# A change to a kernel

A Trainium2 kernel in raw Bass for eight cores. Each change is traced through the code before it is run; then its result is given, and at the end why.

## The inputs

The reference program's inputs, by name, type and shape, before any split over the cores:

~~~text
L0_attn_a_x: float32 [2, 1024, 128]
L0_attn_a_Wq: float32 [128, 128]
L0_attn_a_Wk: float32 [128, 128]
L0_attn_a_Wv: float32 [128, 128]
L0_attn_a_Wo: float32 [128, 128]
L0_attn_a_lq1: float32 [8]
L0_attn_a_lk1: float32 [8]
L0_attn_a_lq2: float32 [8]
L0_attn_a_lk2: float32 [8]
L0_attn_b_Wq: float32 [128, 128]
L0_attn_b_Wk: float32 [128, 128]
L0_attn_b_Wv: float32 [128, 128]
L0_attn_b_Wo: float32 [128, 128]
L0_attn_b_omega: float32 [128, 64]
L0_attn_b_W1: float32 [128, 512]
L0_attn_b_b1: float32 [512]
L0_attn_b_W2: float32 [512, 128]
L0_attn_b_b2: float32 [128]
L0_attn_b_gamma: float32 [128]
L0_attn_b_beta: float32 [128]
L0_ffn_router_w: float32 [128, 8]
L0_ffn_router_b: float32 [8]
L0_ffn_expert_w: float32 [8, 128, 128]
L0_ffn_expert_b: float32 [8, 128]
~~~

## The kernel

This version passes the check below. Parts that the changes do not touch are left out, as marked.

~~~python
import math
from contextlib import ExitStack
import concourse.bass as bass
from concourse import mybir
ISSUE = (
    "AAAAAAAATAAAAA",
    "BABABTBAAPABAABPA",
    "BABAPAPABTPTABHBAABP",
    "BAABPABPABABAPABA",
    "BPABAPABHBPTAABPABH",
    "BAPBAPBAPABABAPBAABPBAABPABHBTPBAABPBAA",
    "BPBAPBAPABABAPBAABPBABAABPBTABHABPBAA",
    "BPBABABAABPBAABPBAPABABPBPTBPBHBP",
    "BDBPBPWBPPBBPBHPBPBPBXPBBRBPBGPP")
DD_AT, WO_AT, X_AT, ROUTER_AT, GATE_AT = 1, 2, 4, 4, 4
RES_D, NORM_AT, GATE_D = 1, 2, 4
SCALE_AFTER = ((), (), (), (), (0, 1), (2, 3, 4), (5,), ())
T_P, KV_P = (9, 12, 16, 18), (10, 14, 17, 20)
PR_P, ST_P = (12, 17, 18, 21, 21), (20, 21, 21, 20, 22, 22)
COPY_A, SCALE_A, EXP_A = (9, 12, 16, 19), (10, 14, 16, 20), (13, 17, 20, 21, 21)
STATS_D, NORM_D = (4, 9, 13, 16), (6, 9, 14, 17)
VA_D, RM_D = (9, 12, 16, 18), (11, 16, 18, 20, 21)
LAST_POS = 24
WEIGH_D = 0
BUSY_START = 14
BUSY_LATER, BUSY_T, BUSY_LATER_X = 13, 3, 2
BUSY_P = (4, 2, 5, 1, 0, 2, 2, 0)
BUSY_NORM2, BUSY_HT, BUSY_OWN, BUSY_OWN_X = 10, 0, 6, 3
CORES = 8
P = 128
BATCHES, S, D = 2, 1024, 128
TB = S // P
QUARTERS = CORES // BATCHES
OWN = TB // QUARTERS
OWN0 = TB - OWN
WO = OWN * P
GT = 4
NG = TB // GT
W5 = GT * P
HEADS = 8
HD = D // HEADS // 2
VD = 2 * HD
PAIR = 2
NPAIR = HEADS // PAIR
HALF = P // 2
TERMS = 6
PITCH = HEADS
CLEARED = 7
MROW = TERMS
PARTS = 3
ROWLEN = 2 * PARTS * PAIR * GT
TWO_ONES = 1.0 + 0x3F80 * 2.0 ** -23
LAMBDA_INIT = 0.8 - 0.6 * math.exp(-0.3 * 6)
ATT_EPS = 1e-5
HEAD_GAIN = 1.0 - LAMBDA_INIT
LN_EPS = 1e-5
SCORE_SCALE = HD ** -0.5
OPERAND_BOUND = 4.0e18
MASKED = -3.0e38
ESLOTS = 6
B_BANKS = (4, 5, 7)
PV_BANK, LAST_BANK = 6, 7
NE = 8
EH = NE // 2
RING = 2
LH, LD, LM = 2, 64, 128
PAIRS = TB // 2
FEAT_EPS = 1e-6
FEAT_SCALE = 1.0 / math.sqrt(LM)
LN2_EPS = 1e6
VW = 96
FF = 512
FC = FF // P
HID_BANKS = (1, 2, 3, 5)
Y_BANKS = (4, 7)
fp32 = mybir.dt.float32
bf16 = mybir.dt.bfloat16
ALU = mybir.AluOpType
ACT = mybir.ActivationFunctionType
AX = mybir.AxisListType
STEPS = [(pair, 1) for pair in range(NPAIR)] + [(pair, 0) for pair in range(NPAIR)]
LAST = len(STEPS) - 1
STEP_TILES = {0: range(GT, TB), 1: range(GT)}
def at_once(width):
    return ((0, 1),) if 2 * width <= W5 else ((0,), (1,))
GROUPS = []
for s, (_, half) in enumerate(STEPS):
    for i in reversed(STEP_TILES[half]):
        if half == 0:
            GROUPS += [(s, i, heads, 0, W5) for heads in at_once(W5)]
        k0 = W5 if half == 0 else 0
        GROUPS += [(s, i, heads, k0, P * (i + 1)) for heads in at_once(P * (i + 1) - k0)]
ROWS, ITEMS = [], []
for s, (_, half) in enumerate(STEPS):
    keys = STEP_TILES[half][-1] + 1
    for kt in range(keys):
        width = min(W5, P * (keys - kt))
        ROWS.append((s, kt, width))
        ITEMS += [(len(ROWS) - 1, heads) for heads in at_once(width)]
def groups_to(s):
    return sum(group[0] <= s for group in GROUPS)
def rows_to(s):
    return sum(row[0] <= s for row in ROWS)
def items_to(row):
    return sum(item[0] <= row for item in ITEMS)
def diagonal(row):
    s, kt, _ = ROWS[row]
    return kt in STEP_TILES[STEPS[s][1]]
def diagonal_row(s):
    return min(row for row in range(len(ROWS)) if ROWS[row][0] == s and diagonal(row))
def diagonals_to(row):
    return sum(diagonal(r) for r in range(row + 1))
ORDER, RING_AT, seen = [], {}, {}
for kind in "".join(ISSUE):
    n = seen.get(kind, 0)
    seen[kind] = n + 1
    ORDER.append((kind, n))
    if kind in "ATH":
        RING_AT[kind, n] = len(RING_AT)
def hybrid_kernel(nc, x_d, pick_d, wqT_d, wkT_d, wvT_d, woT_d, lam_d, bwq_d, bwk_d, bwv_d, bwo_d, omT_d,
                  w1_d, b1_d, w2_d, b2_d, gam_d, bet_d, rw_d, rb_d, ew_d, eb_d, out_d):
    ctx = ExitStack()
    with ctx:
        def sb(name, shape, dt=fp32):
            return ctx.enter_context(nc.sbuf_tensor(name, shape, dt))
        def sem(name):
            return ctx.enter_context(nc.semaphore(name))
        X = sb("X", [P, TB, D])
        arena = sb("arena", [P, 15360])
        E = sb("E", [P, ESLOTS, 2 * PAIR, W5])
        Qop = sb("Qop", [P, NG, HEADS, W5], bf16)
        Kop = sb("Kop", [P, NG, HEADS, W5], bf16)
        Vu = sb("Vu", [P, HEADS, TB, 32])
        NP = sb("NP", [P, len(STEPS), 2, 2, PAIR, GT])
        NM = sb("NM", [P, len(STEPS), 2, PAIR, GT])
        MR = sb("MR", [P, 2, PAIR, GT])
        M3 = sb("M3", [P, len(STEPS), 2, PARTS, PAIR, GT], bf16)
        MT = sb("MT", [ROWLEN, len(STEPS), P], bf16)
        ident = sb("ident", [P, P])
        identb = sb("identb", [P, P], bf16)
        tri_rows = sb("tri_rows", [P, 2, P], bf16)
        tri_keys = sb("tri_keys", [P, 2, HALF], bf16)
        zero_c = sb("zero_c", [P, 1])
        maskT = sb("maskT", [P, P])
        half_c = sb("half_c", [P, TB])
        cpick = sb("cpick", [P, QUARTERS + TB])
        own = cpick[:, 0:QUARTERS]
        before = cpick[:, QUARTERS:QUARTERS + TB]
        wT = sb("wT", [P, 4, D])
        lamv = sb("lamv", [P, 4, HD])
        lamw = sb("lamw", [P, 2, HD])
        lams = sb("lams", [P, 4])
        st = sb("st", [P, TB, 6])
        mv = sb("mv", [P, TB, 2])
        rstd = sb("rstd", [P, TB])
        ve = sb("ve", [P, TB])
        rw = sb("rw", [P, NE])
        rb = sb("rb", [P, NE])
        ew = sb("ew", [P, NE, D])
        ebf = sb("ebf", [NE, D])
        ebr = sb("ebr", [NE, D])
        ebp = sb("ebp", [NE, PARTS, D], bf16)
        eb = sb("eb", [PARTS, NE * D], bf16)
        ones3 = sb("ones3", [PARTS, P], bf16)
        rev = sb("rev", [P, NE])
        bw = sb("bw", [P, 4, D])
        om = sb("om", [P, LH, LM])
        w1 = sb("w1", [P, FF])
        b1 = sb("b1", [P, FC])
        w2 = sb("w2", [P, FC, D])
        b2 = sb("b2", [P, D])
        hsum = sb("hsum", [P, LH])
        pick = sb("pick", [P, 2 * PAIR * (VD + 1)])
        gam = sb("gam", [P, 1])
        bet = sb("bet", [P, 1])
        ps = ctx.enter_context(nc.psum_tensor("ps", [P, 8, W5], fp32))
        def view(big, at, shape):
            n = 1
            for k in shape:
                n *= k
            flat = big[:, at:at + n]
            if len(shape) == 1:
                return flat
            names = "abcd"[:len(shape)]
            return flat.rearrange("p (" + " ".join(names) + ") -> p " + " ".join(names),
                                  **{c: k for c, k in zip(names[1:], shape[1:])})
        Ef = E[:, :, :, :].rearrange("p a b c -> p (a b c)")
        XN = view(arena, 0, [TB, D])
        XT = view(arena, 1024, [S])
        QS = view(arena, 2048, [2, S])
        QR = view(arena, 4096, [2, S])
        QP = view(arena, 6144, [3 * S]).bitcast(bf16).rearrange("p (q t s) -> p q t s", q=2, t=PARTS)
        OT = view(arena, 9216, [2, W5])
        TT = view(arena, 11264, [GT * PAIR * 2, VD])
        SQ = view(arena, 11520, [GT * PAIR, VD])
        RL = view(arena, 11648, [GT * PAIR * 2])
        MS = view(arena, 11664, [len(STEPS), GT * PAIR])
        MV = view(arena, 11728, [len(STEPS), GT * PAIR])
        MI = view(arena, 11792, [len(STEPS), GT * PAIR])
        DD = view(arena, 0, [TB, D])
        OTT = view(arena, 14336, [S])
        FXN = view(arena, 2048, [TB, D])
        FXT = view(arena, 4096, [S])
        EO = view(arena, 6144, [RING, NE, D])
        ES = view(arena, 8192, [RING, D])
        PK = view(arena, 8448, [OWN, D])
        LG = sb("LG", [P, NG, GT, NE])
        LE = sb("LE", [P, NG, GT, NE])
        MX = sb("MX", [P, 5, NG, GT])
        WG = sb("WG", [P, NG, GT, NE])
        BX = view(arena, 0, [TB, D])
        BXT = view(arena, 1024, [S])
        KT = view(arena, 12288, [S])
        KSQ = view(arena, 13312, [S])
        QT = view(arena, 2048, [WO])
        QSQ = view(arena, 2304, [WO])
        EK = view(Ef, 0, [TB, LH, LM])
        EQ = view(Ef, 2048, [OWN, LH, LM])
        KP = view(Ef, 2560, [TB, LH, LM])
        QKPT = view(Ef, 4608, [2, OWN, LH, P])
        VA = sb("VA", [P, TB, LH, VW])
        ST = sb("ST", [P, OWN, LH, VW])
        AM = sb("AM", [P, OWN, LH, P])
        AO = view(Ef, 5632, [OWN, D])
        AOT = view(Ef, 5888, [WO])
        H2 = view(Ef, 6144, [OWN, D])
        HT = view(Ef, 6400, [WO])
        HID = view(Ef, 6656, [FC, WO])
        NN = sb("NN", [P, TB + OWN, LH])
        RM = sb("RM", [P, TB + OWN, LH])
        DN = sb("DN", [P, OWN, LH])
# ... lines 232 to 261 left out
        s_ldq = sem("first_q_operands_loaded")
        s_m = [sem(f"maxima_placed_{s}") for s in range(len(STEPS))]
        s_a = sem("score_group_ready")
        s_ring = sem("score_buffer_read")
# ... lines 266 to 287 left out
        s_x1 = sem("residual_updated")
        ffn = [dict((n, sem(f"ffn{k}_{n}")) for n in (
            "var", "rstd", "xn", "xt", "xte", "lg", "sub", "exp", "w", "e", "m", "sum", "x")) for k in range(2)]
        la = dict((n, sem(f"la_{n}")) for n in (
# ... lines 292 to 296 left out
        MOE = [(NG, GT, 0, (0, 4), (1, 5), WEIGH_D), (1, OWN, OWN0, (6,), (5,), EH)]
        LA_A, LA_B = (6, 4, 6, 4, 6), (7, 5, 7, 5, 7)
        HT_BANKS, WO_BANKS = (2, 4), (3, 5)
        PART_TERMS = ((slice(0, 5, 2), slice(1, 6, 4), slice(3, 4)), (slice(1, 4), slice(4, 6), slice(0, 1)))
        PART_ORDER = [(part, qk) for part in range(PARTS) for qk in (1, 0)]
        def load_operands(queue, n, qk, part, done=None):
            for t in range(TERMS)[PART_TERMS[qk][part]]:
                queue.dma_start((Qop, Kop)[qk][t:P:PITCH, n, :, :],
                                QP[:, qk, part, n * W5:(n + 1) * W5]).then_inc(done or s_ld[n], 16)
        def by_tile(heads):
            return heads.rearrange("p (t x) e -> p t x e", x=PAIR)
        def map_heads(h):
            return TT.rearrange("p (t x h) e -> p t x h e", t=GT, x=PAIR)[:, :, :, h, :]
        def head_roots(k):
            return MI[:, k, :].rearrange("p (t x o) -> p t x o", t=GT, o=1).broadcast_to([P, GT, PAIR, VD])
        def step_heads(k):
            pair, half = STEPS[k]
            tiles = STEP_TILES[half]
            width = PAIR * VD
            return DD[:, tiles[0]:tiles[-1] + 1, pair * width:(pair + 1) * width].rearrange("p t (x e) -> p t x e", x=PAIR)
        @block.sync
        def _(sp):
# ... lines 319 to 335 left out
            def place_maxima(s):
                pair, half = STEPS[s]
                sp.wait_ge(s_ring, RING_AT["T", s] + 1)
                for h in range(2):
                    r0 = HALF * h + MROW
                    sp.dma_start(Qop[r0:r0 + PARTS * PITCH:PITCH, 1 - half, PAIR * pair:PAIR * (pair + 1), :
                                     ].rearrange("k w (t q) -> k (w t) q", t=GT),
                                 MT[ROWLEN // 2 * h:ROWLEN // 2 * (h + 1), s, :]).then_inc(s_m[s], 16)
            for n in range(NG):
                sp.wait_ge(s_clear[n], 2)
                for part, qk in PART_ORDER:
                    if n == 0 and qk == 0:
                        continue
                    sp.wait_ge(s_cut[n][qk], (2, 4, 5)[part])
                    load_operands(sp, n, qk, part)
            for s in range(len(STEPS)):
                place_maxima(s)
            ov = out_d.rearrange("(t p) d -> p t d", p=P)
            for c in range(OWN):
                sp.wait_ge(ffn[1]["x"], c + 1)
                sp.dma_start(ov[:, c, :], X[:, OWN0 + c, :]).then_inc(s_out, 16)
            sp.wait_ge(s_out, 16 * OWN)
        @block.gpsimd
        def _(pool):
            chain = [0]
            def link(ins):
                chain[0] += 1
                ins.then_inc(s_pool, 1)
                pool.wait_ge(s_pool, chain[0])
# ... lines 365 to 372 left out
            def rsqrt(out, var, tmp, eps, done):
                link(pool.tensor_scalar(tmp, var, 1.0, eps, ALU.mult, ALU.add))
                pool.tensor_tensor(out, tmp, half_c[:, 0:1].broadcast_to(tmp.shape), ALU.pow).then_inc(done, 1)
            def layer_rstd(sems, g, tiles, eps=LN_EPS, var="var", done="rstd"):
                r = slice(tiles[0], tiles[-1] + 1)
                pool.wait_ge(sems[var], g + 1)
                rsqrt(rstd[:, r], mv[:, r, 1], ve[:, r], eps, sems[done])
            pool.wait_ge(s_cst, 2)
            for g in range(NG):
                layer_rstd({"var": s_var, "rstd": s_rstd}, g, range(g * GT, (g + 1) * GT))
            pool.tensor_copy(identb[:, :], ident[:, :]).then_inc(s_oz, 1)
            link(pool.memset(tri_rows[:, :, :], 0.0))
# ... lines 385 to 413 left out
            def split(s):
                _, half = STEPS[s]
                if half == 0:
                    pool.wait_ge(s_comb, sum(1 - hf for _, hf in STEPS[:s + 1]))
                else:
                    pool.wait_ge(s_ring, RING_AT["A", groups_to(s) - 1] + 1)
# ... lines 420 to 425 left out
                pool.wait_ge(s_sstep, s * 3 + 1)
                pool.tensor_tensor(rem, src, part[0], ALU.subtract).then_inc(s_sstep, 1)
                pool.wait_ge(s_sstep, s * 3 + 2)
                pool.tensor_copy(part[1], rem).then_inc(s_sstep, 1)
                pool.wait_ge(s_sstep, s * 3 + 3)
                pool.tensor_tensor(part[2], rem, part[1], ALU.subtract).then_inc(s_split, 1)
            def mask(row):
                _, kt, _ = ROWS[row]
                q0 = P * (kt % GT)
                pool.wait_ge(s_exp, 2 * items_to(row))
                diag = E[:, row % ESLOTS, :, q0:q0 + P]
                pool.affine_select(out=diag, in_=diag, compare_op=ALU.is_ge, fill=0.0, base=0,
                                   pattern=[[0, 2 * PAIR], [1, P]], channel_multiplier=-1).then_inc(s_mask, 1)
            def early_loads():
                pool.dma_start(rw[:, :], rw_d).then_inc(s_rw, 16)
                pool.memset(om[:, :, :], 0.0).then_inc(s_omz, 1)
                pool.wait_ge(s_omz, 1)
                for h in range(LH):
                    pool.dma_start(om[h * LD:(h + 1) * LD, h, :], omT_d).then_inc(s_om, 16)
                link(pool.memset(ones3[:, :], 1.0))
                pool.wait_ge(s_ebl, 16)
                link(pool.tensor_copy(ebp[:, 0, :], ebf[:, :]))
                link(pool.tensor_tensor(ebr[:, :], ebf[:, :], ebp[:, 0, :], ALU.subtract))
                link(pool.tensor_copy(ebp[:, 1, :], ebr[:, :]))
                link(pool.tensor_tensor(ebp[:, 2, :], ebr[:, :], ebp[:, 1, :], ALU.subtract))
            early_loads()
            def late_constants():
                for k in range(PARTS):
                    pool.dma_start(eb[k:k + 1, :].rearrange("o (e d) -> o e d", e=NE), ebp[:, k, :]).then_inc(s_ebd, 16)
                link(pool.memset(hsum[:, :], 0.0))
                for h in range(LH):
                    link(pool.memset(hsum[h * LD:(h + 1) * LD, h:h + 1], 0.5))
                for e in range(NE):
                    last = pool.memset(rev[:, e:e + 1], float(NE - e))
                last.then_inc(s_cst, 1)
                link(pool.memset(VA[:, :, :, LD + 1:VW], 0.0))
                pool.wait_ge(s_w2, 16 * 13)
                pool.tensor_copy(VA[:, :, :, LD:LD + 1],
                                 before.rearrange("p (t h o) -> p t h o", h=1, o=1).broadcast_to([P, TB, LH, 1])
                                 ).then_inc(la["vz"], 1)
            late_constants()
            def add_heads(k):
                pool.wait_ge(s_ring, RING_AT["H", k] + 1)
                pool.tensor_tensor(step_heads(k), map_heads(0), map_heads(1), ALU.add).then_inc(s_add, 1)
                pool.wait_ge(s_add, k + 1)
                if k:
                    pool.wait_ge(s_hs, k)
                pool.tensor_tensor(by_tile(SQ), step_heads(k), step_heads(k), ALU.mult).then_inc(s_sq, 1)
            def root(k):
                pool.wait_ge(s_mv, k + 1)
                pool.tensor_tensor(MI[:, k, :], MV[:, k, :], half_c[:, :], ALU.pow).then_inc(s_root, 1)
            def scale_heads(k):
                pool.wait_ge(s_hs, k + 1)
                pool.tensor_scalar(MV[:, k, :], MS[:, k, :], HEAD_GAIN ** -2 / VD, HEAD_GAIN ** -2 * ATT_EPS,
                                   ALU.mult, ALU.add).then_inc(s_mv, 1)
                root(k)
                pool.wait_ge(s_root, k + 1)
                pool.tensor_tensor(step_heads(k), step_heads(k), head_roots(k), ALU.mult).then_inc(s_hn, 1)
            for kind, n in ORDER:
                if kind == "A" and n + 1 == groups_to(GROUPS[n][0]):
                    split(GROUPS[n][0])
                if kind == "B":
                    row = ITEMS[n][0]
                    s = ROWS[row][0]
                    if n + 1 == items_to(row) and diagonal(row):
                        if row == diagonal_row(LAST):
                            scale_heads(LAST - 1)
                            layer_rstd(ffn[0], 0, range(0, GT))
                        mask(row)
                        if row + 1 == rows_to(s):
                            for k in SCALE_AFTER[s]:
                                scale_heads(k)
                if kind == "H":
                    add_heads(n)
            root(LAST)
            layer_rstd(ffn[0], 1, range(GT, TB))
            def features(t):
                pool.wait_ge(la["ex"], 4 * (t // 2 + 1))
                pool.tensor_scalar(KP[:, t, :, :].rearrange("p a b -> p (a b)"),
                                   EK[:, t, :, :].rearrange("p a b -> p (a b)"), FEAT_SCALE, FEAT_EPS,
                                   ALU.mult, ALU.add).then_inc(la["kp"], 1)
            def root_pair(p):
                layer_rstd(la, p, range(2 * p, 2 * p + 2))
            for p in range(PAIRS - 1):
                root_pair(p)
            features(0)
            features(1)
            root_pair(PAIRS - 1)
            for t in range(2, TB - 2):
                features(t)
            features(TB - 2)
            layer_rstd(la, 0, range(OWN0, TB), LN2_EPS, "var2", "rstd2")
            layer_rstd(ffn[1], 0, range(OWN0, TB))
        @block.scalar
        def _(act):
            act.dma_start(X[:, GT:TB, :], x_d.rearrange("(t p) d -> p t d", p=P)[:, GT:TB, :]).then_inc(s_x[1], 16)
            act.wait_ge(s_zero, 1)
            act.copy(Qop[:, 1, :, :].bitcast(fp32),
                     zero_c[:, :].rearrange("p (a b) -> p a b", a=1).broadcast_to([P, HEADS, W5 // 2])
                     ).then_inc(s_clear[1], 1)
            for g in range(NG):
                act.wait_ge(s_xt, g + 1)
                act.copy(XT[:, g * W5:(g + 1) * W5], ps[:, g, :]).then_inc(s_xte, 1)
            for n in range(NG):
                cols = slice(n * W5, (n + 1) * W5)
                for part, src in ((0, QS), (1, QR)):
                    for qk in (1, 0):
                        act.wait_ge(s_cut[n][qk], 2 * part + 1)
                        act.copy(QP[:, qk, part, cols], src[:, qk, cols]).then_inc(s_cut[n][qk], 1)
            for g in range(NG):
                act.wait_ge(s_vp, g + 1)
                src = ps[:, 6 + g, :].rearrange("p (t h d) -> p h t d", t=GT, h=HEADS)
                dst = Vu[:, :, g * GT:(g + 1) * GT, 0:VD]
                for h in range(HEADS):
                    last = act.copy(dst[:, h, :, :], src[:, h, :, :])
                last.then_inc(s_ve, 1)
            act.wait_ge(s_lsum, 1)
            act.activation(lams[:, 2:4], lams[:, 0:2], ACT.Exp).then_inc(s_act, 1)
            def exp_item(m):
                row, heads = ITEMS[m]
                width = ROWS[row][2]
                if row >= ESLOTS:
                    act.wait_ge(s_pv, row - ESLOTS + 1)
                for h in range(2):
                    c = 2 * m + h
                    act.wait_ge(s_b, c + 1)
                    src = ps[:, B_BANKS[c % len(B_BANKS)], 0:len(heads) * width]
                    dst = E[:, row % ESLOTS, 2 * heads[0] + h:2 * heads[-1] + h + 1:2, W5 - width:W5]
                    act.activation(dst, src.rearrange("p (x q) -> p x q", x=len(heads)), ACT.Exp, scale=SCORE_SCALE
                                   ).then_inc(s_exp, 1)
            def store_outputs(s):
                act.wait_ge(s_pv, rows_to(s))
                if s >= 2:
                    act.wait_ge(s_hp, s - 1)
                act.copy(OT[:, s % 2, :], ps[:, PV_BANK, :]).then_inc(s_pve, 1)
            def copy_heads(g):
                act.wait_ge(s_oT2, g + 1)
                act.copy(OTT[:, g * W5:(g + 1) * W5], ps[:, HT_BANKS[g], :]).then_inc(s_oT2e, 1)
            def copy_x(k, g):
                _, gt, t0, xbanks, _, _ = MOE[k]
                act.wait_ge(ffn[k]["xt"], g + 1)
                c0 = (t0 + g * gt) * P
                act.copy(FXT[:, c0:c0 + gt * P], ps[:, xbanks[g], 0:gt * P]).then_inc(ffn[k]["xte"], 1)
            def gate_exp(k, g):
                gt = MOE[k][1]
                act.wait_ge(ffn[k]["sub"], g + 1)
                act.activation(LE[:, g, 0:gt, :], LG[:, g, 0:gt, :], ACT.Exp).then_inc(ffn[k]["exp"], 1)
            for kind, n in ORDER:
                if kind == "B":
                    exp_item(n)
                if kind == "P" and n + 1 == rows_to(ROWS[n][0]):
                    store_outputs(ROWS[n][0])
                if kind == "D":
                    copy_heads(0)
# ... lines 580 to 583 left out
            def copy_pair(p):
                act.wait_ge(la["xt"], p + 1)
                act.copy(BXT[:, p * WO:(p + 1) * WO], ps[:, LA_A[p], 0:WO]).then_inc(la["xte"], 1)
            def scale_pair(p):
                act.wait_ge(la["qk"], p + 1)
                src = ps[:, LA_B[p], 0:WO]
                act.activation(KT[:, p * WO:(p + 1) * WO], src, ACT.Copy, scale=LD ** -0.25)
                act.activation(KSQ[:, p * WO:(p + 1) * WO], src, ACT.Square, scale=LD ** -0.25).then_inc(la["qke"], 1)
                if p == PAIRS - 1:
                    act.activation(QT, ps[:, LA_B[p], WO:W5], ACT.Copy, scale=LD ** -0.25)
                    act.activation(QSQ, ps[:, LA_B[p], WO:W5], ACT.Square, scale=LD ** -0.25).then_inc(la["qke"], 1)
            def exp_pair(p):
                act.wait_ge(la["rm"], p + 1)
                for k in range(2):
                    for h in range(LH):
                        at = (k * LH + h) * LM
                        dst = EK[:, 2 * p + k, h, :] if p < PAIRS else EQ[:, k, h, :]
                        act.activation(dst, ps[:, LA_A[p], at:at + LM], ACT.Exp,
                                       bias=RM[:, 2 * p + k, h:h + 1]).then_inc(la["ex"], 1)
            def pairs_act(at):
                for p in range(PAIRS + 1):
                    if p < PAIRS and at == COPY_A[p]:
                        copy_pair(p)
                    if p < PAIRS and at == SCALE_A[p]:
                        scale_pair(p)
                    if at == EXP_A[p]:
                        exp_pair(p)
            def ffn_act(k):
                f = ffn[k]
                ng, gt, t0, xbanks, lbanks, de = MOE[k]
                def weigh(n):
# ... lines 615 to 629 left out
                for n in range(ng * gt):
                    if ng > 1 and n == DD_AT:
                        copy_heads(1)
                    if ng > 1 and n == X_AT:
                        copy_x(k, 1)
                    if ng > 1 and n == GATE_AT:
                        gate_exp(k, 1)
                    if k == 0:
# ... lines 638 to 658 left out
        def _(pe):
            def transposes(bank, srcs, done):
                for k, src in enumerate(srcs):
                    last = pe.transpose(ps[:, bank, k * P:(k + 1) * P], src, ident[:, :])
                last.then_inc(done, 1)
# ... lines 664 to 683 left out
            def buffer(kind, n):
                at = RING_AT[kind, n]
                if at >= 2:
                    pe.wait_ge(s_ring, at - 1)
                return 2 * (at % 2)
            def score_group(n):
                s, i, heads, k0, k1 = GROUPS[n]
                pair, half = STEPS[s]
                width = k1 - k0
                if n == 0:
                    pe.wait_ge(s_oz, CLEARED)
                    pe.wait_ge(s_ld[0], 16 * TERMS)
                    pe.wait_ge(s_ldq, 16 * TERMS)
                if half == 0 and GROUPS[n - 1][0] != s:
                    pe.wait_ge(s_ld[1], 16 * 2 * TERMS)
                first = buffer("A", n)
                diag = k1 == P * (i + 1)
                for j, x in enumerate(heads):
                    for h in range(2):
                        r = slice(HALF * h, HALF * (h + 1))
                        last = pe.matmul(ps[:, first + h, j * width:(j + 1) * width],
                                         Qop[r, i // GT, PAIR * pair + x, i % GT * P:(i % GT + 1) * P],
                                         Kop[r, k0 // W5, PAIR * pair + x, 0:width], start=True, stop=not diag)
                    for k in range(2 * diag):
                        for h in range(2):
# ... lines 709 to 713 left out
            def score_item(m):
                row, heads = ITEMS[m]
                s, kt, width = ROWS[row]
                pair, half = STEPS[s]
                if m == 0:
                    for qk in (1, 0):
                        pe.wait_ge(s_cut[1][qk], 1)
                    pe.wait_ge(s_ve, NG)
                if m == 0 or ROWS[ITEMS[m - 1][0]][0] != s:
                    pe.wait_ge(s_m[s], 32)
                if 2 * m >= len(B_BANKS) - 1:
                    pe.wait_ge(s_exp, 2 * m + 2 - len(B_BANKS))
                for j, x in enumerate(heads):
                    for h in range(2):
                        r = slice(HALF * h, HALF * (h + 1))
                        last = pe.matmul(ps[:, B_BANKS[(2 * m + h) % len(B_BANKS)], j * width:(j + 1) * width],
                                         Kop[r, kt // GT, PAIR * pair + x, kt % GT * P:(kt % GT + 1) * P],
                                         Qop[r, 1 - half, PAIR * pair + x, W5 - width:W5], start=True, stop=True)
                        if x == heads[-1]:
                            last.then_inc(s_b, 1)
            def outputs(row):
                s, kt, width = ROWS[row]
                pe.wait_ge(s_exp, 2 * items_to(row))
                if diagonal(row):
                    pe.wait_ge(s_mask, diagonals_to(row))
                if kt == 0 and s:
                    pe.wait_ge(s_pve, s)
                if row == 0:
                    pe.wait_ge(s_vone, 1)
                done = row + 1 == rows_to(s)
                for x in range(PAIR):
                    for h in range(2):
                        col = 32 * (2 * x + h)
                        last = pe.matmul(ps[col:col + 32, PV_BANK, W5 - width:W5],
                                         Vu[:, PAIR * STEPS[s][0] + x, kt, :],
                                         E[:, row % ESLOTS, 2 * x + h, W5 - width:W5], start=kt == 0, stop=done)
                last.then_inc(s_pv, 1)
            def transpose_maxima(s):
                pe.wait_ge(s_split, s + 1)
                pe.transpose(ps[0:ROWLEN, buffer("T", s), 0:P // 2].bitcast(bf16),
                             M3[:, s, :, :, :, :].rearrange("p a b c d -> p (a b c d)"), identb[:, :]).then_inc(s_mt, 1)
            def head_products(k, bank):
                pe.wait_ge(s_pve, k + 1)
                if k == 0:
                    pe.wait_ge(s_lamr, 1)
                for q in range(GT):
                    last = pe.matmul(ps[:, bank, q * 2 * PAIR * (VD + 1):(q + 1) * 2 * PAIR * (VD + 1)],
                                     OT[:, k % 2, q * P:(q + 1) * P], pick[:, :], start=True, stop=True)
                last.then_inc(s_hp, 1)
            def keep_busy(bank, n):
                for _ in range(n):
                    pe.matmul(ps[:, bank, :], identb[:, :], Kop[:, 0, 0, :], start=True, stop=True)
            def transpose_heads(g, k):
                pe.wait_ge(s_hn, k + 1)
                transposes(HT_BANKS[g], [DD[:, g * GT + j, :] for j in range(GT)], s_oT2)
            def project_heads(g):
                pe.wait_ge(s_oT2e, g + 1)
                for k in range(GT):
                    t = g * GT + k
                    last = pe.matmul(ps[:, WO_BANKS[g], k * P:(k + 1) * P], OTT[:, t * P:(t + 1) * P], wT[:, 3, :],
                                     start=True, stop=True)
                last.then_inc(s_wo, 1)
            def head_x(k, g):
                _, gt, t0, xbanks, _, _ = MOE[k]
                pe.wait_ge(ffn[k]["xn"], g + 1)
                transposes(xbanks[g], [FXN[:, t0 + g * gt + j, :] for j in range(gt)], ffn[k]["xt"])
            def head_router(k, g):
                _, gt, t0, _, lbanks, _ = MOE[k]
                pe.wait_ge(ffn[k]["xte"], g + 1)
                for j in range(gt):
                    t = t0 + g * gt + j
                    last = pe.matmul(ps[:, lbanks[g], j * NE:(j + 1) * NE], FXT[:, t * P:(t + 1) * P],
                                     rw[:, :], start=True, stop=True)
                last.then_inc(ffn[k]["lg"], 1)
            def biases(k, n):
                first, de = 2 * (n % RING), MOE[k][5]
                if n >= RING:
                    act_done = (NE - de) // EH * (n - RING + 1)
                    pe.wait_ge(ffn[k]["m"], act_done)
                    if de:
                        pe.wait_ge(ffn[k]["sum"], n - RING + 1)
                elif k == 0:
                    pe.wait_ge(*((ffn[k]["sub"], 1), (s_x1, 1))[n])
                for b in range(2):
                    pe.matmul(ps[:, first + b, :], ones3[:, :], eb[:, b * W5:(b + 1) * W5], start=True, stop=False)
            def experts(k, n, banks=range(2)):
                t, first = MOE[k][2] + n, 2 * (n % RING)
                for b in banks:
                    pe.matmul(ps[:, first + b, :], FXT[:, t * P:(t + 1) * P],
                              ew[:, b * EH:(b + 1) * EH, :].rearrange("p e d -> p (e d)"), start=False, stop=True
                              ).then_inc(ffn[k]["e"], 1)
            for kind, n in ORDER:
                if kind == "A":
                    score_group(n)
                if kind == "T":
                    transpose_maxima(n)
                if kind == "B":
                    score_item(n)
                if kind == "P":
                    outputs(n)
                if kind == "H":
                    head_products(n, buffer("H", n))
                if kind == "D":
                    pe.wait_ge(s_ring, RING_AT["H", LAST - 2] + 1)
                    transpose_heads(0, GT - 1)
                if kind == "W":
                    project_heads(0)
                if kind == "X":
                    pe.wait_ge(s_w2, 16 * 13)
                    pe.wait_ge(s_rw, 16)
                    pe.wait_ge(s_ring, RING_AT["H", LAST - 1] + 1)
                    head_x(0, 0)
                if kind == "R":
                    head_router(0, 0)
                    pe.wait_ge(s_ebd, 48)
            biases(0, 0)
            experts(0, 0, range(1))
            def transpose_pair(p):
                pe.wait_ge(la["xn"], p + 1)
                if p >= 2:
                    pe.wait_ge(la["ex"], 4 * (p - 1))
                transposes(LA_A[p], [BX[:, 2 * p + j, :] for j in range(2)], la["xt"])
            def project_pair(p):
                pe.wait_ge(*((s_ht, 1), (ffn[0]["sub"], NG), (la["nn"], 1), (la["nn"], 2))[p])
                pe.wait_ge(la["xte"], p + 1)
                bxt = BXT[:, p * WO:(p + 1) * WO]
                last = pe.matmul(ps[:, LA_B[p], 0:WO], bw[:, 1, :], bxt, start=True, stop=True)
                if p == PAIRS - 1:
                    last = pe.matmul(ps[:, LA_B[p], WO:W5], bw[:, 0, :], bxt, start=True, stop=True)
                last.then_inc(la["qk"], 1)
                for k in range(2):
                    last = pe.matmul(ps[:, LA_A[p], WO + k * P:WO + (k + 1) * P], bxt[:, k * P:(k + 1) * P], bw[:, 2, :],
                                     start=True, stop=True)
                last.then_inc(la["v"], 1)
            def feature_products(p):
                kt, ksq = (KT, KSQ) if p < PAIRS else (QT, QSQ)
                at = 2 * p if p < PAIRS else 0
                pe.wait_ge(la["qke"], p + 1 if p < PAIRS - 1 else PAIRS + 1)
                if p == PAIRS:
                    pe.wait_ge(la["nn"], PAIRS - 1)
                for k in range(2):
                    last = pe.matmul(ps[:, LA_B[p], LH * k:LH * (k + 1)], ksq[:, (at + k) * P:(at + k + 1) * P], hsum[:, :],
                                     start=True, stop=True)
                last.then_inc(la["nt"], 1)
                pe.wait_ge(la["ve"], min(p + 1, PAIRS))
                if p == PAIRS:
                    pe.wait_ge(la["ex"], 4 * (PAIRS - 1))
                for k in range(2):
                    last = pe.matmul(ps[:, LA_A[p], k * LH * LM:(k + 1) * LH * LM],
                                     kt[:, (at + k) * P:(at + k + 1) * P],
                                     om[:, :, :].rearrange("p a b -> p (a b)"), start=True, stop=True)
                last.then_inc(la["pr"], 1)
            def state_products(t):
                pe.wait_ge(la["kp"], t + 1)
                if t == 0:
                    pe.wait_ge(ffn[0]["m"], (NE - MOE[0][-1]) // EH * TB)
                    pe.wait_ge(ffn[0]["sum"], TB)
                at = 0 if t < OWN0 else VW
                for h in range(LH):
                    last = pe.matmul(ps[:, h, at:at + VW], KP[:, t, h, :], VA[:, t, h, :],
                                     start=t in (0, OWN0), stop=t >= OWN0 - 1)
                if t == OWN0:
                    last.then_inc(la["st"], 1)
            def pairs_pe(at):
                for p in range(PAIRS + 1):
                    if p < PAIRS and at == T_P[p]:
                        transpose_pair(p)
                    if p < PAIRS and at == KV_P[p]:
                        project_pair(p)
                    if at == PR_P[p]:
                        feature_products(p)
                for t in range(OWN0):
                    if at == ST_P[t]:
                        state_products(t)
            def ffn_pe(k):
                f = ffn[k]
                ng, gt, t0, xbanks, lbanks, de = MOE[k]
                if k == 0:
                    pe.wait_ge(s_exp, 2 * len(ITEMS))
                    head_products(LAST, LAST_BANK)
                    experts(0, 0, range(1, 2))
                    biases(0, 1)
# ... lines 896 to 903 left out
                for n in range(ng * gt):
                    if k == 0:
                        if n == DD_AT:
                            transpose_heads(1, LAST)
                        if n == WO_AT:
                            project_heads(1)
# ... lines 910 to 923 left out
                if k == 0:
                    for at in range(2 * TB, LAST_POS):
                        if at == 2 * TB:
                            pe.wait_ge(f["m"], (NE - de) // EH * (TB - 1))
                        keep_busy(0 if at <= min(ST_P) else 3, BUSY_P[at - 2 * TB])
                        pairs_pe(at)
            pe.wait_ge(s_cst, 3)
# ... lines 931 to 976 left out
        def _(dve):
            chain = [0]
            def fence(ins):
                chain[0] += 1
                ins.then_inc(s_dve, 1)
                dve.wait_ge(s_dve, chain[0])
            def stats(tiles, src, done):
                for t in tiles:
                    last = dve.bn_stats(st[:, t, :], src(t))
                fence(last)
                for t in tiles:
                    last = dve.bn_aggr(mv[:, t, :], st[:, t, :])
                last.then_inc(done, 1)
            def normalise(tiles, dst, src, done):
                for t in tiles:
                    last = dve.tensor_scalar(dst(t), src(t), mv[:, t, 0:1], rstd[:, t:t + 1], ALU.subtract, ALU.mult)
                last.then_inc(done, 1)
            def tiles_of(g):
                return range(g * GT, (g + 1) * GT)
            dve.memset(Qop[:, 0, :, :].bitcast(fp32), 0.0).then_inc(s_clear[0], 1)
            for g in range(NG):
# ... lines 998 to 1008 left out
            for n in range(NG):
                cols = slice(n * W5, (n + 1) * W5)
                for qk in (1, 0):
                    dve.wait_ge(s_qk, 2 * n + 2 - qk)
                    dve.tensor_scalar(QS[:, qk, cols], ps[:, 2 + 2 * n + 1 - qk, :], OPERAND_BOUND, -OPERAND_BOUND,
                                      ALU.min, ALU.max).then_inc(s_cut[n][qk], 1)
                for qk in (1, 0):
                    dve.wait_ge(s_cut[n][qk], 2)
# ... lines 1017 to 1022 left out
            def lambdas():
                dve.wait_ge(s_act, 1)
                fence(dve.tensor_tensor(lams[:, 0:1], lams[:, 3:4], lams[:, 2:3], ALU.subtract))
                fence(dve.tensor_scalar(lams[:, 1:2], lams[:, 0:1], 1.0, -LAMBDA_INIT, ALU.mult, ALU.add))
                dve.wait_ge(s_pick, 2 * PAIR)
                second = pick[:, :].rearrange("p (x h e) -> p x h e", x=PAIR, h=2)[:, :, 1, 0:VD]
                dve.tensor_scalar(second, second, lams[:, 1:2], None, ALU.mult).then_inc(s_lamr, 1)
            def maximum(n):
                s, i, heads, k0, k1 = GROUPS[n]
                half = STEPS[s][1]
                first = 2 * (RING_AT["A", n] % 2)
                dve.wait_ge(s_a, n + 1)
                to = NP[:, s, 0 if k1 == W5 else 1] if half == 0 else NM[:, s]
                dve.tensor_reduce(to[:, :, heads[0]:heads[-1] + 1, i % GT],
                                  ps[:, first:first + 2, 0:len(heads) * (k1 - k0)].rearrange(
                                      "p h (x w) -> p h x w", x=len(heads)),
                                  AX.X, ALU.max, negate=True).then_inc(s_ring, 1)
                if half == 0 and n + 1 == groups_to(s):
                    dve.wait_ge(s_ring, RING_AT["A", n] + 1)
                    dve.tensor_tensor(NM[:, s, :, :, :], NP[:, s, 0], NP[:, s, 1], ALU.min).then_inc(s_comb, 1)
            def store_maxima(s):
                dve.wait_ge(s_mt, s + 1)
                dve.tensor_copy(MT[:, s, :], ps[0:ROWLEN, 2 * (RING_AT["T", s] % 2), 0:P // 2].bitcast(bf16)
                                ).then_inc(s_ring, 1)
            def products(bank):
                return ps[:, bank, 0:GT * PAIR * 2 * (VD + 1)].rearrange("p (g e) -> p g e", e=VD + 1)
            def invert_sums(k, bank):
                dve.wait_ge(s_hp, k + 1)
                dve.reciprocal(RL, products(bank)[:, :, VD]).then_inc(s_hq, 1)
            def divide(k, bank, done):
                dve.wait_ge(s_hq, k + 1)
                if k:
                    dve.wait_ge(s_add, k)
                dve.tensor_tensor(TT, products(bank)[:, :, 0:VD],
                                  RL.rearrange("p (g o) -> p g o", o=1).broadcast_to([P, GT * PAIR * 2, VD]),
                                  ALU.mult).then_inc(done, 1)
            def sum_squares(k):
                dve.wait_ge(s_sq, k + 1)
                dve.tensor_reduce(MS[:, k, :], SQ, AX.X, ALU.add).then_inc(s_hs, 1)
            def end_head(k, bank):
                invert_sums(k, bank)
                divide(k, bank, s_ht)
                dve.wait_ge(s_ht, 1)
                dve.tensor_tensor(step_heads(k), map_heads(0), map_heads(1), ALU.add).then_inc(s_add, 1)
                dve.wait_ge(s_add, k + 1)
                dve.tensor_tensor(by_tile(SQ), step_heads(k), step_heads(k), ALU.mult).then_inc(s_sq, 1)
                sum_squares(k)
                dve.wait_ge(s_hs, k + 1)
                dve.tensor_scalar(MV[:, k, :], MS[:, k, :], HEAD_GAIN ** -2 / VD, HEAD_GAIN ** -2 * ATT_EPS,
                                  ALU.mult, ALU.add).then_inc(s_mv, 1)
            def scale_head(k):
                dve.wait_ge(s_root, k + 1)
                dve.tensor_tensor(step_heads(k), step_heads(k), head_roots(k), ALU.mult).then_inc(s_hn, 1)
            waiting = []
            for kind, n in ORDER:
# ... lines 1078 to 1081 left out
                if kind in "AT":
                    for k in waiting:
                        sum_squares(k)
                    waiting = []
                if kind == "T" and n == 0:
                    lambdas()
                if kind == "H":
# ... lines 1089 to 1095 left out
            def residual(g):
                dve.wait_ge(s_wo, g + 1)
                xg = X[:, g * GT:(g + 1) * GT, :].rearrange("p a b -> p (a b)")
                dve.tensor_tensor(xg, ps[:, WO_BANKS[g], :], xg, ALU.add).then_inc(s_x1, 1)
            def pick_own():
                dve.wait_ge(s_x1, NG)
                mine = X[:, OWN0:TB, :]
                fence(dve.scalar_tensor_tensor(out=mine, in0=mine, scalar=own[:, 3:4], in1=PK, op0=ALU.mult, op1=ALU.add))
                fence(dve.scalar_tensor_tensor(out=mine, in0=X[:, 2 * OWN:3 * OWN, :], scalar=own[:, 2:3], in1=mine,
                                               op0=ALU.mult, op1=ALU.add))
            def ffn_dve(k, before_logits, pairs_dve):
                f = ffn[k]
                ng, gt, t0, xbanks, lbanks, de = MOE[k]
                def b4(a):
                    return a.rearrange("p (t o) -> p t o", o=1).broadcast_to([P, gt, NE])
                def logits(g):
                    dve.wait_ge(f["lg"], g + 1)
                    src = ps[:, lbanks[g], 0:gt * NE].rearrange("p (t e) -> p t e", t=gt)
                    lg = LG[:, g, 0:gt, :]
                    fence(dve.tensor_tensor(lg, src, rb[:, :].rearrange("p (o e) -> p o e", o=1).broadcast_to([P, gt, NE]),
                                            ALU.add))
                    fence(dve.tensor_reduce(MX[:, 0, g, 0:gt], lg, AX.X, ALU.max))
                    dve.tensor_tensor(lg, lg, b4(MX[:, 0, g, 0:gt]), ALU.subtract).then_inc(f["sub"], 1)
# ... lines 1119 to 1132 left out
                def weigh(n):
                    g, j = n // gt, n % gt
                    dve.wait_ge(f["w"], g + 1)
                    dve.wait_ge(f["e"], 2 * n + 1)
                    fence(dve.tensor_tensor(
                        EO[:, n % RING, 0:de, :], ps[:, 2 * (n % RING), :].rearrange("p (e d) -> p e d", e=EH),
                        WG[:, g, j, 0:de].rearrange("p (e o) -> p e o", o=1).broadcast_to([P, de, D]), ALU.mult))
                def combine(n):
                    g, j, t = n // gt, n % gt, t0 + n
                    eo = EO[:, n % RING, :, :]
                    dve.wait_ge(f["m"], (NE - de) // EH * (n + 1))
                    dve.tensor_reduce(ES[:, n % RING, :], eo.rearrange("p e d -> p d e"), AX.X, ALU.add).then_inc(f["sum"], 1)
                    dve.wait_ge(f["sum"], n + 1)
                    dve.tensor_tensor(X[:, t, :], ES[:, n % RING, :], X[:, t, :], ALU.add).then_inc(f["x"], 1)
# ... lines 1147 to 1149 left out
                if k == 0:
                    end_head(LAST, LAST_BANK)
                    scale_head(LAST)
                if de:
                    for n in range(RING):
# ... lines 1155 to 1167 left out
            def norm_ffn(k, g, tiles):
                f = ffn[k]
                dve.wait_ge(f["var"], g + 1)
                dve.wait_ge(f["rstd"], g + 1)
                normalise(tiles, lambda t: FXN[:, t, :], lambda t: X[:, t, :], f["xn"])
            def start_first():
                dve.wait_ge(s_w2, 16 * 13)
                residual(0)
                dve.wait_ge(s_x1, 1)
                stats(tiles_of(0), lambda t: X[:, t, :], ffn[0]["var"])
                norm_ffn(0, 0, tiles_of(0))
                fence(dve.tensor_scalar(PK, X[:, 0:OWN, :], own[:, 0:1], None, ALU.mult))
                fence(dve.scalar_tensor_tensor(out=PK, in0=X[:, OWN:2 * OWN, :], scalar=own[:, 1:2], in1=PK,
                                               op0=ALU.mult, op1=ALU.add))
            def start_later():
                residual(1)
                pick_own()
                stats(tiles_of(1), lambda t: X[:, t, :], ffn[0]["var"])
            def stats_pair(p):
                dve.wait_ge(ffn[0]["x"], 2 * p + 2)
                stats((2 * p, 2 * p + 1), lambda t: X[:, t, :], la["var"])
            def store_values(p):
                if p == 0:
                    dve.wait_ge(la["vz"], 1)
                dve.wait_ge(la["v"], p + 1)
                dve.tensor_tensor(VA[:, 2 * p:2 * p + 2, :, 0:LD],
                                  ps[:, LA_A[p], WO:W5].rearrange("p (t h d) -> p t h d", t=2, h=LH),
                                  before[:, 2 * p:2 * p + 2].rearrange("p (t h d) -> p t h d", h=1, d=1
                                                                      ).broadcast_to([P, 2, LH, LD]),
                                  ALU.mult).then_inc(la["ve"], 1)
            def offsets(p):
                rm = RM[:, 2 * p:2 * p + 2, :].rearrange("p t h -> p (t h)")
                nn = NN[:, 2 * p:2 * p + 2, :].rearrange("p t h -> p (t h)")
                dve.wait_ge(la["nt"], p + 1)
                dve.tensor_copy(nn, ps[:, LA_B[p], 0:2 * LH]).then_inc(la["nn"], 1)
                dve.wait_ge(la["pr"], p + 1)
                fence(dve.tensor_reduce(rm, ps[:, LA_A[p], :].rearrange("p (h m) -> p h m", m=LM),
                                        AX.X, ALU.max))
                dve.wait_ge(la["nn"], p + 1)
                fence(dve.tensor_tensor(rm, rm, nn, ALU.subtract))
                dve.scalar_tensor_tensor(out=rm, in0=rm, scalar=-1.0, in1=nn, op0=ALU.mult, op1=ALU.subtract
                                         ).then_inc(la["rm"], 1)
            def normalise_pair(p):
                dve.wait_ge(la["var"], p + 1)
                dve.wait_ge(la["rstd"], p + 1)
                normalise((2 * p, 2 * p + 1), lambda t: BX[:, t, :], lambda t: X[:, t, :], la["xn"])
            def pairs_dve(at):
                for p in range(PAIRS):
                    if at == STATS_D[p]:
                        stats_pair(p)
                for p in range(PAIRS + 1):
                    if p < PAIRS and at == NORM_D[p]:
                        normalise_pair(p)
                    if p < PAIRS and at == VA_D[p]:
                        store_values(p)
                    if at == RM_D[p]:
                        offsets(p)
# ... lines 1225 to 1227 left out
            def state(c):
                dve.wait_ge(la["st"], 1)
                src = ps[:, 0:LH, c * VW:(c + 1) * VW]
                if c == 0:
                    dve.tensor_copy(ST[:, 0, :, :], src).then_inc(la["ste"], 1)
                else:
                    dve.wait_ge(la["ste"], c)
                    dve.tensor_tensor(ST[:, c, :, :], src, ST[:, c - 1, :, :], ALU.add).then_inc(la["ste"], 1)
            def causal(c):
                dve.wait_ge(la["at"], c + 1)
                dve.tensor_tensor(AM[:, c, :, :], ps[:, 2 + c, 0:LH * P].rearrange("p (h q) -> p h q", h=LH),
                                  maskT[:, :].rearrange("p (o q) -> p o q", o=1).broadcast_to([P, LH, P]),
                                  ALU.mult).then_inc(la["ate"], 1)
# ... lines 1241 to 1264 left out
            def start_second():
                dve.wait_ge(la["b"], 1)
                for c in range(OWN):
                    dve.wait_ge(la["y"], c + 1)
                    dve.tensor_tensor(X[:, OWN0 + c, :], ps[:, Y_BANKS[c], 0:D], X[:, OWN0 + c, :], ALU.add
                                      ).then_inc(la["x"], 1)
                dve.wait_ge(la["x"], OWN)
                stats(mine, lambda t: X[:, t, :], ffn[1]["var"])
                norm_ffn(1, 0, mine)
            ffn_dve(1, start_second, None)
def kernel(**inputs):
# ... lines 1276 to 1281 left out
    def unit_columns(w):
        return w.T.reshape(D, HEADS, 2 * HD).transpose(0, 2, 1).reshape(D, D)
    shared = [
        ("a_wqT", unit_columns(g[a + "Wq"])), ("a_wkT", unit_columns(g[a + "Wk"])),
# ... lines 1286 to 1306 left out
    args = [nc.dram_tensor(name, arr.shape, _mybir.dt.from_np(arr.dtype), kind="ExternalInput").ap()
            for name, arr in first + shared]
    args.append(nc.dram_tensor("out", (WO, D), _mybir.dt.float32, kind="ExternalOutput").ap())
    hybrid_kernel(nc, *args)
    r = _run(nc, feeds, core_ids=list(range(CORES)))
    out = _np.stack([r.results[core]["out"] for core in range(CORES)])
    return out.reshape(BATCHES, S, D)
~~~

## The check

Each version is built for the chip and then run in the instruction-level simulator with its race detector on. The run must end, and the outputs must be finite and agree with the reference within bounds. A version can fail by a data race, a semaphore race, a deadlock, NaN or inf, wrong values, a read of memory that it has not written, or a refusal by the build. The simulator fills memory that was never written with NaN and refuses most reads of bytes that still belong to an earlier tile.

## Change 1, to the kernel above

~~~diff
--- before.py
+++ after.py
@@ -3,18 +3,18 @@
 import concourse.bass as bass
 from concourse import mybir
 ISSUE = (
-    "AAAAAAAATAAAAA",
-    "BABABTBAAPABAABPA",
-    "BABAPAPABTPTABHBAABP",
-    "BAABPABPABABAPABA",
-    "BPABAPABHBPTAABPABH",
-    "BAPBAPBAPABABAPBAABPBAABPABHBTPBAABPBAA",
-    "BPBAPBAPABABAPBAABPBABAABPBTABHABPBAA",
-    "BPBABABAABPBAABPBAPABABPBPTBPBHBP",
-    "BDBPBPWBPPBBPBHPBPBPBXPBBRBPBGPP")
+    "AAAAAAAAAATAAAA",
+    "BABABAABAPABAPTABAPAPAA",
+    "BABABAPABHBAABPBABAABPTBAABPBAABPABA",
+    "BAPBPTBAPABABHBA",
+    "BAABPBAABPBAPPABTPABAPABHBAPBAABPBABABAA",
+    "BPBAPTBAABPBAABP",
+    "BAABPBTAABPBPABHBAPBAABPBAABPBAABPAB",
+    "BPBTHBPBPBPBP",
+    "BBPBHBPBPPBBPBHBPBPBDBPWBPPPXRG")
 DD_AT, WO_AT, X_AT, ROUTER_AT, GATE_AT = 1, 2, 4, 4, 4
 RES_D, NORM_AT, GATE_D = 1, 2, 4
-SCALE_AFTER = ((), (), (), (), (0, 1), (2, 3, 4), (5,), ())
+SCALE_AFTER = ((), (), (0,), (1,), (2,), (3,), (4,), ())
 T_P, KV_P = (9, 12, 16, 18), (10, 14, 17, 20)
 PR_P, ST_P = (12, 17, 18, 21, 21), (20, 21, 21, 20, 22, 22)
 COPY_A, SCALE_A, EXP_A = (9, 12, 16, 19), (10, 14, 16, 20), (13, 17, 20, 21, 21)
@@ -78,7 +78,7 @@
 ALU = mybir.AluOpType
 ACT = mybir.ActivationFunctionType
 AX = mybir.AxisListType
-STEPS = [(pair, 1) for pair in range(NPAIR)] + [(pair, 0) for pair in range(NPAIR)]
+STEPS = [(pair, half) for pair in range(NPAIR) for half in (1, 0)]
 LAST = len(STEPS) - 1
 STEP_TILES = {0: range(GT, TB), 1: range(GT)}
 def at_once(width):
@@ -106,8 +106,6 @@
 def diagonal(row):
     s, kt, _ = ROWS[row]
     return kt in STEP_TILES[STEPS[s][1]]
-def diagonal_row(s):
-    return min(row for row in range(len(ROWS)) if ROWS[row][0] == s and diagonal(row))
 def diagonals_to(row):
     return sum(diagonal(r) for r in range(row + 1))
 ORDER, RING_AT, seen = [], {}, {}
@@ -488,15 +486,15 @@
                     row = ITEMS[n][0]
                     s = ROWS[row][0]
                     if n + 1 == items_to(row) and diagonal(row):
-                        if row == diagonal_row(LAST):
-                            scale_heads(LAST - 1)
-                            layer_rstd(ffn[0], 0, range(0, GT))
                         mask(row)
                         if row + 1 == rows_to(s):
                             for k in SCALE_AFTER[s]:
                                 scale_heads(k)
                 if kind == "H":
                     add_heads(n)
+                if kind == "H" and n >= LAST - 2:
+                    scale_heads(n)
+            layer_rstd(ffn[0], 0, range(0, GT))
             root(LAST)
             layer_rstd(ffn[0], 1, range(GT, TB))
             def features(t):
@@ -815,7 +813,7 @@
                     head_products(n, buffer("H", n))
                 if kind == "D":
                     pe.wait_ge(s_ring, RING_AT["H", LAST - 2] + 1)
-                    transpose_heads(0, GT - 1)
+                    transpose_heads(0, LAST - 1)
                 if kind == "W":
                     project_heads(0)
                 if kind == "X":
~~~

### Trace

1. The diff, hunk by hunk.
 - `ISSUE` is rewritten: the order of A, B, P, T and H, and of D, W, X, R and G, on PE, ACT, DVE and Pool. It touches ring banks 0-3, B banks 4, 5, 7, the E slots, and `s_ring`, `s_b`, `s_exp`, `s_pv`, `s_pve`.
 - `SCALE_AFTER` moves the `scale_heads` calls (MV, MI, DD, `s_mv`, `s_root`, `s_hn`).
 - `STEPS` now alternates halves 1, 0 per pair, which reorders `GROUPS`, `ROWS` and `ITEMS`.
 - `diagonal_row` is removed.
 - Pool: `scale_heads(LAST - 1)` and `layer_rstd(ffn[0], 0, ...)` leave the diagonal test. `scale_heads(n)` now follows `add_heads(n)` for n of 5 and 6, and the rstd follows the loop.
 - PE: `transpose_heads(0, LAST - 1)` replaces `GT - 1`.

2. Sizes under the new `STEPS`. `at_once(width)` gives one entry up to width 256, otherwise two.
 - A half-1 step has key widths 512, 384, 256, 128: 4 rows and 2+2+1+1 = 6 items. It also has 6 score groups.
 - A half-0 step has 8 rows: five of width 512, then 384, 256, 128, so 10+2+1+1 = 14 items. Its groups are 4·2 + 6 = 14.
 - Totals: 48 rows, 80 items, 80 groups. Cumulative rows by step are 4, 12, 16, 24, 28, 36, 40, 48. Cumulative items and groups are both 6, 20, 26, 40, 46, 60, 66, 80.

3. Does each T follow its step's groups? A per line: 14, 12, 15, 5, 16, 5, 13, 0, 0, which sums to 80. The A count before each T is 10, 21, 35, 42, 52, 63, 69, 80, against needs of 6, 20, 26, 40, 46, 60, 66, 80. Every split therefore precedes its transpose, and `RING_AT["A", groups_to(s) - 1]` exists for every s.

4. Do the loads cover the earlier use of half 0? `score_group` has `if half == 0 and GROUPS[n - 1][0] != s` and then `pe.wait_ge(s_ld[1], 16 * 2 * TERMS)`, so step 1's first group waits. SP issues both load loops before any `place_maxima`, and these do not depend on step 0's maxima. `place_maxima(s)` writes `Qop[..., 1 - half, pair heads]`, a region that belongs to one step, and only after `s_ring` has passed that step's T. No overlap arises from the alternation.

5. H counts: lines 3, 4, 5, 7 and 8 have one each and line 9 has two, so 7 (steps 0-6). `head_products(LAST, LAST_BANK)` in `ffn_pe` serves step 7. H0 comes with 5 P issued (4 needed), H1 with 12 (12), H2 with 18 (16), H3 with 27 (24), H4 with 32 (28). All five are late enough.

6. Do the B letters reach 80 and the P letters 48? Counting in fives:
 - Line 2, BABAB AABAP ABAPT ABAPA PAA: 6 B, 4 P.
 - Line 3, BABAB APABH BAABP BABAA BPTBA ABPBA ABPAB A: 14 B, 5 P.
 - Line 4, BAPBP TBAPA BABHB A: 6 B, 3 P.
 - Line 5, BAABP BAABP BAPPA BTPAB APABH BAPBA ABPBA BABAA: 14 B, 8 P.
 - Line 6, BPBAP TBAAB PBAAB P: 6 B, 4 P.
 - Line 7, BAABP TBAAB PBPAB HBAPB AABPB AABPB AABPA B: 14 B, 7 P.
 - Line 8, BPBTH BPBPB PBP: 6 B, 5 P.
 - Line 9, BBPBH BPBPP BBPBH BPBPB DBPWB PPPXR G: 3+2+3+3+2 = 13 B, and 1+3+1+2+1+3 = 11 P.
 B totals 66 + 13 = 79, and P totals 36 + 11 = 47. Step 7 needs 14 items and 8 rows: items 66..79 and rows 40..47.

7. The old text counted the same way: its B per line is 6, 6, 6, 6, 14, 14, 14, 14 = 80, with line 9 holding 14 B. Its P is 2+4+3+4+8+7+8+12 = 48. The constants 80 and 48 are thus what the passing order supplied exactly, and no later code supplies a further item.

8. What follows from the missing item 79 and row 47? `exp_item(n)` runs for each B in `ORDER` and increments `s_exp` once for each of two h values. With B numbered 0..78 it reaches 2·79 = 158. In `ffn_pe(0)`, PE executes `pe.wait_ge(s_exp, 2 * len(ITEMS))`, that is 160. No printed increment brings `s_exp` past 158.
 Second, `store_outputs` runs on ACT when `n + 1 == rows_to(ROWS[n][0])`. For step 7 that needs n = 47, but P stops at n = 46. Hence `s_pve` stays at 7, while `head_products(LAST, ...)` asks `pe.wait_ge(s_pve, k + 1)` = 8. PE stops at the first of these waits. DVE's `end_head(LAST, ...)` then waits on `s_hp` = 8, Pool's `root(LAST)` on `s_mv`, and SP on `ffn[1]["x"]`.

9. Pool's last mask goes too: row 47 is diagonal, and `n + 1 == items_to(row)` = 80 is never true. The matching `outputs(47)` is never issued either, so this adds no further wait.

10. Earlier stop or error? E slots: before each B, PE needs exp of the preceding item, whose row r needs `s_pv` at r - 5. At item 20 that is 6 with 9 P issued; at item 40 it is 18 with 20 P. No stall there. Scaling: k = 0..4 at the ends of steps 2..6 each follow H0..H4, then 5 and 6 follow their own `add_heads`, so `s_hn` rises in order to 7, which `transpose_heads(0, LAST - 1)` awaits.
 When `s_hs` arrives for k of 4 to 6 depends on the DVE loop's left-out lines, which are not guessed at. If they delay `sum_squares`, the outcome is another stall, not a different kind of fault.

11. Weighing. New operands have unchanged shapes, no ring key is missing while building, and the removed `diagonal_row` has no remaining printed use. The short last line of `ISSUE` is certain on every schedule: one score item and one output row are never issued, yet PE waits for 160 exponentials and eight stored outputs. The forecast is a deadlock at `pe.wait_ge(s_exp, 2 * len(ITEMS))`, if the run does not stall sooner on `s_hs`.

Verdict before the run: it deadlocks (chance of passing: 4 in 100).

### Result

The version deadlocked.

~~~text
DeadlockException: Deadlock detected!
simulate(): machine quiescent with 23 timeline(s) still parked — deadlock:
  core 0 I-126: parked on SemWait { wait: SyncWait { sync_type: semaphore, id: 195, ant_name: Some("ffn1_x"), wait_mode: sem_ge_imm, wait_value: Some(1), wait_reg: None }, receive_overhead_ns: 0 }
  core 0 I-2374: parked on SemWait { wait: SyncWait { sync_type: semaphore, id: 152, ant_name: Some("chunk_exponentiated"), wait_mode: sem_ge_imm, wait_value: Some(160), wait_reg: None }, receive_overhead_ns: 12 }
  core 0 I-2998: parked on SemWait { wait: SyncWait { sync_type: semaphore, id: 157, ant_name: Some("heads_as_tokens"), wait_mode: sem_ge_imm, wait_value: Some(8), wait_reg: None }, receive_overhead_ns: 7 }
  core 0 I-472: parked on SemWait { wait: SyncWait { sync_type: semaphore, id: 163, ant_name: Some("head_variances_ready"), wait_mode: sem_ge_imm, wait_value: Some(8), wait_reg: None }, receive_overhead_ns: 35 }
[cut]
~~~

## Trying a fix

Step 8 found it: PE's `chunk_exponentiated` wait for 160 stops at 158, because `ISSUE` lacks item 79. DVE's `heads_as_tokens` 8, Pool's `head_variances_ready` 8 and SP's `ffn1_x` 1 follow. The message is cut there. One more B and P, before X, are needed.

~~~diff
--- before.py
+++ after.py
@@ -12,5 +12,5 @@
     "BAABPBTAABPBPABHBAPBAABPBAABPBAABPAB",
     "BPBTHBPBPBPBP",
-    "BBPBHBPBPPBBPBHBPBPBDBPWBPPPXRG")
+    "BBPBHBPBPPBBPBHBPBPBDBPWBPBPPPXRG")
 DD_AT, WO_AT, X_AT, ROUTER_AT, GATE_AT = 1, 2, 4, 4, 4
 RES_D, NORM_AT, GATE_D = 1, 2, 4
~~~

`ISSUE` now gives 80 B and 48 P, so `s_exp` reaches 160 and `s_pve` 8. Item 79 precedes row 47's output; its slot needs 42 outputs, and 45 are issued. `store_outputs(7)` needs `s_hp` of 6, which H5 supplies. The parked waits show that PE and Pool had passed their `ORDER` loops, including `s_hn` of 7. The remaining risk is a race or a later wait that the deadlock hid, partly in left-out lines. Chance of passing: 88 in 100.

The patched version passed the check.

The run confirms that one more `B` and `P` cure the deadlock and that no race or later wait was behind it; the patched version was not run on a chip. It gives up nothing of the change. "before X" is not "needed" for the `P`: the first kernel ends `BXPBBRBPBGPP`, with its last `P` after X. Matching `heads_as_tokens` and `head_variances_ready` to `s_hp` and `s_mv` rests on left-out declarations, so it is only likely. The declaration of `s_exp` is left out too, but the wait value 160 is `2 * len(ITEMS)`.

## Why change 1 failed

The rule comes from the code: `ORDER` is built only from the letters of `ISSUE`, while the waits at the end use totals from `STEPS`. Nothing in the printed code compares the two. Before the change only the exact count of the hand-written letters kept them equal.

A chip should hang too: no instruction can supply the counts, and the Trainium skill's page on debugging hangs lists unsatisfiable semaphore waits as a cause (not run).

The trace in hindsight. The forecast was right, for the true cause. Steps 6 and 8 decided it.

Step 6 miscopies one line: "BAABP TBAAB" should be `BAABPBTAAB`; its counts, 14 `B` and 7 `P`, still hold.

Step 10 left open an earlier stall on `s_hs`, because DVE lines are left out. The first result settles it: PE parks at 160, past the D wait for `s_hn` of 7, so steps 0 to 6 were scaled. The patched version then ran to its end, so no later stall was hidden either.

To carry over. When an issue string is rewritten by hand together with the step order, count each letter over all lines and compare it with the lengths of the lists it indexes and with the totals that later waits demand.
